# A change to a kernel

A Trainium2 kernel in raw Bass. Each change is traced through the code before it is run; then its result is given, and at the end why.

## The inputs

From the reference program:

~~~python
kernel_name = 'mk_adj_seq_d1_adj_512_59c920'
~~~

The reference program's inputs, by name, type and shape:

~~~text
x: float32 [128, 64, 512]
adj: bool [128, 64, 64]
L0_gnn_ln1_g: float32 [512]
L0_gnn_ln1_b: float32 [512]
L0_gnn_ln2_g: float32 [512]
L0_gnn_ln2_b: float32 [512]
L0_gnn_Wq: float32 [512, 512]
L0_gnn_bq: float32 [512]
L0_gnn_Wk: float32 [512, 512]
L0_gnn_bk: float32 [512]
L0_gnn_Wv: float32 [512, 512]
L0_gnn_bv: float32 [512]
L0_gnn_Wo: float32 [512, 512]
L0_gnn_bo: float32 [512]
L0_gnn_W1: float32 [512, 2048]
L0_gnn_b1: float32 [2048]
L0_gnn_W2: float32 [2048, 512]
L0_gnn_b2: float32 [512]
~~~

## The kernel

This version passes the check below. Parts that the changes do not touch are left out, as marked.

~~~python
import concourse.bass as bass
from concourse import mybir
from contextlib import ExitStack
def graph_layer(nc: bass.Bass, x, adj, ln1_g, ln1_b, ln2_g, ln2_b, Wq, bq, Wk, bk, Wv, bv, Wo, bo, W1, b1, W2, b2,
                out):
    fp32 = mybir.dt.float32
    f32r = mybir.dt.float32r
    u8 = mybir.dt.uint8
    ALU = mybir.AluOpType
    ACT = mybir.ActivationFunctionType
    AX = mybir.AxisListType
    GRAPHS, NODES, DIM = x.shape
    FF = W1.shape[1]
    HEADS, DH = 8, DIM // 8
    P = 128
# ... lines 16 to 18 left out
    QSCALE = float(DH) ** -0.5
    KC = DIM // P
    HP = HEADS // 2
    FC = FF // P
    GS = P // NODES
    SL = 4
    TOK = SL * P
    GT = TOK // NODES
    TILES = GRAPHS * NODES // TOK
    UNITS = 3 * KC
    Q0, K0, V0 = 0, KC, 2 * KC
# ... lines 30 to 40 left out
    with ctx:
        def keep(name, shape, dt=fp32):
            return ctx.enter_context(nc.sbuf_tensor(name, shape, dt))
        def sem(name):
            return ctx.enter_context(nc.semaphore(name))
        ident = keep("ident", [P, P])
        ones = keep("ones", [P, P])
        g1_col = keep("g1_col", [P, KC])
        b1n_col = keep("b1n_col", [P, KC])
        g2_col = keep("g2_col", [P, KC])
        b2n_col = keep("b2n_col", [P, KC])
        bq_col = keep("bq_col", [P, KC])
        bk_col = keep("bk_col", [P, KC])
        bv_col = keep("bv_col", [P, KC])
        bh_col = keep("bh_col", [P, FC])
        bo_row = keep("bo_row", [P, DIM])
# ... lines 57 to 70 left out
        def at(name, slot, shape, dt=fp32):
            return nc.alloc_sbuf_tensor_at(name, shape, dt, offset=base + int(slot * CH))
        wq_hi = at("wq_hi", 0, [P, KC, DIM], f32r)
        wq_lo = at("wq_lo", 4, [P, KC, DIM], f32r)
        wk_hi = at("wk_hi", 8, [P, KC, DIM], f32r)
        wk_lo = at("wk_lo", 12, [P, KC, DIM], f32r)
        wv_hi = at("wv_hi", 16, [P, KC, DIM], f32r)
        wv_lo = at("wv_lo", 20, [P, KC, DIM], f32r)
        zT_hi = [at(f"zT_hi{j}", 32 - 8 * j, [P, KC, TOK], f32r) for j in range(2)]
        zT_lo = [at(f"zT_lo{j}", 36 - 8 * j, [P, KC, TOK], f32r) for j in range(2)]
        wo_hi = at("wo_hi", 40, [P, KC, DIM], f32r)
        wo_lo = at("wo_lo", 44, [P, KC, DIM], f32r)
        qT = [at(f"qT{j}", 68 - 12 * j, [P, HP, TOK]) for j in range(2)]
        kT = [at(f"kT{j}", 72 - 12 * j, [P, HP, TOK]) for j in range(2)]
        v = [at(f"v{j}", 76 - 12 * j, [P, SL, DIM]) for j in range(2)]
        xs = at("xs", 80, [P, SL, DIM])
        z = at("z", 84, [P, 2, DIM])
# ... lines 88 to 102 stand in the diff
                at("raw1_3", 36, [P, FF])]
        off1 = at("off1", 97, [P, DIM])
        w2_hi = at("w2_hi", 32, [P, FC, DIM], f32r)
        w2_lo = at("w2_lo", 48, [P, FC, DIM], f32r)
        yT_hi = [at(f"yT_hi{j}", 68 + 8 * j, [P, KC, TOK], f32r) for j in range(2)]
        yT_lo = [at(f"yT_lo{j}", 72 - 8 * j, [P, KC, TOK], f32r) for j in range(2)]
        ys = [at("ys0", 80, [P, SL, DIM]), at("ys1", 86, [P, SL, DIM])]
# ... lines 110 to 112 left out
        raw2 = at("raw2", 96, [P, 2, DIM])
        def bank(name, shape):
            return ctx.enter_context(nc.psum_tensor(name, shape, fp32))
        ps_unit = [bank(f"ps_unit{j}", [P, DIM]) for j in range(2)]
        ps_zT = bank("ps_zT", [P, KC, P])
# ... lines 118 to 123 stand in the diff
        ident_set = sem("ident_set")
        cols_loaded = sem("cols_loaded")
        rows_loaded = sem("rows_loaded")
        raw_loaded = [sem(f"raw_loaded{m}") for m in range(4)]
        w_hi_ready = sem("w_hi_ready")
        w_ready = sem("w_ready")
        bias_mm = sem("bias_mm")
        bias_ready = sem("bias_ready")
# ... lines 132 to 134 left out
        bq_added = sem("bq_added")
# ... lines 136 to 138 left out
        mask_ready = sem("mask_ready")
# ... lines 140 to 147 left out
        unit_done = sem("unit_done")
        unit_out = sem("unit_out")
        s_done = sem("s_done")
# ... lines 151 to 160 left out
        oT_hi_ready = sem("oT_hi_ready")
        oT_ready = sem("oT_ready")
        o_done = sem("o_done")
        xr_ready = sem("xr_ready")
        x1_ready = sem("x1_ready")
        x1_stored = [sem(f"x1_stored{t}") for t in range(SL)]
# ... lines 167 to 172 stand in the diff
        w1_bias_ready = sem("w1_bias_ready")
        raw2_loaded = [sem(f"raw2_loaded{j}") for j in range(2)]
        w2_hi_ready = sem("w2_hi_ready")
        w2_ready = sem("w2_ready")
        y_loaded = [[sem(f"y_loaded{j}_{t}") for t in range(SL)] for j in range(2)]
# ... lines 178 to 189 left out
        LN2 = TILES * SL
        @block.sync
        def _(sp):
            def load_x(i, t):
                if not (isinstance(i, int) and i < 1):
                    sp.wait_ge(z_ready, 4 * (i - 1) + t + 1)
                sp.dma_start(xs[:, t, :], x_v[i, t, :, :]).then_inc(x_loaded[t], 16)
            def load_xr(i, t):
                if not first(i):
                    sp.wait_ge(x1_stored[t], 16 * i)
                sp.dma_start(xr[:, t, :], x_v[i, t, :, :]).then_inc(xr_loaded[t], 16)
# ... lines 201 to 204 left out
            def store_x1(i, t):
                sp.wait_ge(x1_ready, 4 * i + t + 1)
                sp.dma_start(x1_v[i, t, :, :], xr[:, t, :]).then_inc(x1_stored[t], 16)
            for t in range(SL):
                load_x(0, t)
            for c, dst in ((ln1_g, g1_col), (ln1_b, b1n_col), (bq, bq_col), (bk, bk_col), (bv, bv_col)):
                sp.dma_start(dst[:, :], c).then_inc(cols_loaded, 16)
            for m, w in enumerate((Wq, Wk, Wv, Wo)):
                sp.dma_start(raw[m][:, :, :], chunked(w)).then_inc(raw_loaded[m], 16)
            for c, dst in ((ln2_g, g2_col), (ln2_b, b2n_col), (b1, bh_col)):
                sp.dma_start(dst[:, :], c).then_inc(rows_loaded, 16)
            for c, dst in ((bo, bo_row), (b2, by_row)):
                sp.dma_start(dst[:, :], row(c)).then_inc(rows_loaded, 16)
# ... lines 218 to 225 left out
            def attention_tile(i, j, more=True, next_x=True):
                sp.wait_ge(mask_ready, i + 1)
                for t in range(SL):
                    if next_x:
                        load_x(i + 3, t)
                    store_x1(i, t)
                    if more and t:
                        load_xr(i + 1, t - 1)
                if more:
                    load_xr(i + 1, SL - 1)
                if next_x or (isinstance(i, int) and i + 2 < TILES):
                    load_adj(i + 2, j)
            w1_v = W1.rearrange("(c p) n -> c p n", p=P)
            def load_raw1(c):
                sp.dma_start(raw1[c][:, :], w1_v[c, :, :]).then_inc(raw1_loaded[c], 16)
            def load_y(i, j, t):
                if isinstance(i, int) and i < 2:
                    sp.wait_ge(x1_stored[t], 16 * (i + 1))
                    if i == 0:
                        sp.wait_ge(z_ready, LN2)
                else:
                    sp.wait_ge(out_stored[t], 16 * (i - 1))
                sp.dma_start(ys[j][:, t, :], x1_v[i, t, :, :]).then_inc(y_loaded[j][t], 16)
# ... lines 249 to 253 left out
            sp.wait_ge(w_ready, 4 * KC)
            sp.wait_ge(off_ready, 4)
# ... lines 256 to 258 left out
            sp.wait_ge(unit_done, UNITS * (TILES - 1))
# ... lines 260 to 263 left out
            attention_tile(TILES - 2, 0, next_x=False)
            for t in range(SL):
                store_x1(TILES - 1, t)
            for t in range(SL):
                sp.wait_ge(x1_stored[t], 16 * TILES)
            w2_v = W2.rearrange("(c p) n -> c p n", p=P)
            def load_raw2(c):
# ... lines 271 to 277 stand in the diff
            for t in range(SL):
                load_y(1, 1, t)
            for c in range(2, FC):
                load_raw2(c)
            def store_out(i, j, t):
                sp.wait_ge(out_ready, 4 * i + t + 1)
                sp.dma_start(out_v[i, t, :, :], ys[j][:, t, :]).then_inc(out_stored[t], 16)
# ... lines 285 to 296 left out
            for t in range(SL):
                sp.wait_ge(out_stored[t], 16 * TILES)
        @block.gpsimd
        def _(pool):
# ... lines 301 to 303 left out
            pool.memset(ones[:, :], 1.0).then_inc(ident_set, 1)
# ... lines 305 to 307 left out
            def add_chunks(m):
                pool.wait_ge(prod_ready, KC * (m + 1))
                pool.tensor_tensor(prod[:, 0:2, :], prod[:, 0:2, :], prod[:, 2:4, :], ALU.add).then_inc(prod_halved, 1)
                pool.wait_ge(prod_halved, m + 1)
                pool.tensor_tensor(off[:, m, :], prod[:, 0, :], prod[:, 1, :], ALU.add).then_inc(off_ready, 1)
            def norm_power(m, slot):
                pool.wait_ge(moments_ready, m + 1)
                pool.tensor_tensor(var_eps[:, slot, :], moments[:, slot, 1:2], eps[:, :], ALU.add)\
                    .then_inc(vareps_ready, 1)
                pool.wait_ge(vareps_ready, m + 1)
                pool.tensor_tensor(rstd[:, slot, :], var_eps[:, slot, :], neg_half[:, :], ALU.pow)\
                    .then_inc(rstd_ready, 1)
            def add_bias(i, t):
                pool.wait_ge(xr_loaded[t], 16 * (i + 1))
# ... lines 322 to 331 stand in the diff
                    if t < norms:
                        norm_power(4 * (i + 2) + t + 1, (t + 1) % 2)
                    add_bias(i, t)
            with pool.Fori(0, (TILES - 4) // 2) as pair:
                i = 2 * pair
                attention_tile(i)
                attention_tile(i + 1)
            attention_tile(TILES - 4)
            attention_tile(TILES - 3, norms=SL - 1)
            attention_tile(TILES - 2, norms=0)
            def norm_rows(m, i, j, t):
                norm_power(LN2 + m, t % 2)
# ... lines 344 to 352 stand in the diff
                i = 2 * pair
                for j in range(2):
                    for t in range(SL):
                        norm_rows(4 * (i + j) + t, i + j, j, t)
        @block.scalar
        def _(act):
            def cut_hi(w_hi, m, c, g):
                act.activation(w_hi[:, c, :], raw[m][:, c, :], ACT.Copy, scale=g).then_inc(w_hi_ready, 1)
            def out_zT(m, src, hi, t):
                act.wait_ge(zT_done, m + 1)
                act.activation(hi[:, :, t * P:(t + 1) * P], src[:, :, :], ACT.Copy).then_inc(zT_hi_ready, 1)
            def out_unit(i, j, u):
                act.wait_ge(unit_done, UNITS * i + u + 1)
                ps = ps_unit[u % 2]
                if u < K0:
                    ins = act.activation(qT[j][:, u, :], ps[:, :], ACT.Identity, bias=bq_col[:, u:u + 1],
                                         scale=QSCALE)
                elif u < V0:
                    c = u - K0
                    ins = act.activation(kT[j][:, c, :], ps[:, :], ACT.Identity, bias=bk_col[:, c:c + 1])
                else:
                    ins = act.activation(v[j][:, u - V0, :], ps[:, :], ACT.Copy)
                ins.then_inc(unit_out, 1)
            def out_pT(n):
                act.wait_ge(pT_done, n + 1)
                act.activation(probsT[:, :, :], ps_pT[:, :, :], ACT.Copy).then_inc(pT_ready, 1)
            def out_o(n):
                act.wait_ge(pv_done, n + 1)
                for g in range(GS):
                    act.activation(oT_hi[:, :, g * NODES:(g + 1) * NODES],
                                   ps_o[g][:, 0:HP * NODES].rearrange("p (h q) -> p h q", q=NODES), ACT.Copy)\
                       .then_inc(oT_hi_ready, 1)
# ... lines 385 to 393 stand in the diff
                    act.wait_ge(raw_loaded[m], 16)
                cut_hi((wq_hi, wk_hi, wv_hi, wo_hi)[m], m, c, g1_col[:, c:c + 1] if m < 3 else 1.0)
            def weigh(m):
                if m:
                    act.wait_ge(off_ready, m)
# ... lines 399 to 426 stand in the diff
                    if project:
                        out_unit(i + 1, 1 - j, 3 * t)
                    out_o(n)
                    if project or t < SL - 1:
                        exps(n + 1)
                    if project:
                        out_unit(i + 1, 1 - j, 3 * t + 1)
                    if norm:
# ... lines 435 to 440 stand in the diff
                   .then_inc(w1_hi_ready, 1)
            with act.Fori(0, (TILES - 2) // 2) as pair:
# ... lines 443 to 459 stand in the diff
            def gelu(n, c, s):
                act.wait_ge(h_done, n + 1)
                if not (isinstance(n, int) and n < 2):
                    act.wait_ge(h_parts_ready, n - 1)
                act.activation(h[:, s, :], ps_unit[s][:, :], ACT.Gelu, bias=bh_col[:, c:c + 1]).then_inc(h_ready, 1)
            act.wait_ge(o_done, SL * TILES)
            act.wait_ge(w1_ready, KC)
            cut_w2(0)
            act.wait_ge(w1_bias_ready, 1)
# ... lines 469 to 486 left out
        def _(dve):
            def cut_lo(w_hi, w_lo, m, c, g, n):
                dve.wait_ge(w_hi_ready, n + 1)
                dve.scalar_tensor_tensor(out=w_lo[:, c, :], in0=raw[m][:, c, :], scalar=g,
                                         in1=w_hi[:, c, :].bitcast(fp32), op0=ALU.mult, op1=ALU.subtract)\
                   .then_inc(w_ready, 1)
            def row_stats(m, s, rows, behind=None):
                dve.bn_stats(stats[:, s, :], rows).then_inc(stats_ready, 1)
                dve.wait_ge(stats_ready, m + 1)
                if behind is not None:
                    behind()
                dve.bn_aggr(moments[:, s, :], stats[:, s, :]).then_inc(moments_ready, 1)
            def stats_x(i, t, behind=None):
                dve.wait_ge(x_loaded[t], 16 * (i + 1))
                row_stats(4 * i + t, t % 2, xs[:, t, :], behind)
            def normalise(m, s, rows, alternate=False):
                dve.wait_ge(rstd_ready, m + 1)
                if not (isinstance(m, int) and m < 2):
                    dve.wait_ge(zT_done, m - 1 if alternate else m)
                dve.tensor_scalar(z[:, s if alternate else 0, :], rows, moments[:, s, 0:1], rstd[:, s, 0:1], ALU.subtract, ALU.mult)\
                   .then_inc(z_ready, 1)
            def turn(m):
                dve.wait_ge(z_ready, m + 1)
                rows = z[:, 0, :].rearrange("p (c f) -> p c f", f=P)
                for a in range(0, P, 32):
                    for b in range(0, P, 32):
                        ins = dve.transpose(zT[b:b + 32, :, a:a + 32], rows[a:a + 32, :, b:b + 32])
                ins.then_inc(zT_done, 1)
            def lo_zT(m, src, hi, lo, t):
                dve.wait_ge(zT_hi_ready, m + 1)
                cols = slice(t * P, (t + 1) * P)
                dve.tensor_tensor(lo[:, :, cols], src[:, :, :], hi[:, :, cols].bitcast(fp32), ALU.subtract)\
                   .then_inc(zT_ready, 1)
            def make_mask(i, j):
                if isinstance(i, int):
                    dve.wait_ge(adj_loaded[j], 32 * (i // 2 + 1))
                else:
                    dve.wait_ge(adj_loaded[j], 16 * (i - j) + 32)
                dve.tensor_scalar(mask[:, j, :, :], adj_b[:, j, :, :], KEEP, NEG, ALU.mult, ALU.add)\
                   .then_inc(mask_ready, 1)
            def softmax_front(n, i, j, t):
                dve.wait_ge(s_done, n + 1)
                dve.wait_ge(mask_ready, i + 1)
                m = mask[:, j, GS * t:GS * (t + 1), :].rearrange("p (a g) k -> p a g k", a=1)\
                    .to_broadcast([P, HP, GS, NODES])
                dve.tensor_tensor(probs[:, :, :, :], ps_s[:, :, :, :], m, ALU.min).then_inc(masked, 1)
                dve.wait_ge(masked, n + 1)
                p3 = probs[:, :, :, :].rearrange("p h g k -> p (h g) k")
                dve.tensor_reduce(rowmax[:, :], p3, AX.X, ALU.max).then_inc(rowmax_ready, 1)
                dve.wait_ge(rowmax_ready, n + 1)
                dve.tensor_tensor(p3, p3, spread(rowmax), ALU.subtract).then_inc(shifted, 1)
            def spread(rows):
                return rows[:, :].rearrange("p (h a) -> p h a", a=1).to_broadcast([P, GS * HP, NODES])
            def softmax_back(n):
                dve.wait_ge(exp_ready, n + 1)
                p3 = probs[:, :, :, :].rearrange("p h g k -> p (h g) k")
                dve.tensor_reduce(rowsum[:, :], p3, AX.X, ALU.add).then_inc(rowsum_ready, 1)
                dve.wait_ge(rowsum_ready, n + 1)
                dve.reciprocal(rowrec[:, :], rowsum[:, :]).then_inc(rowrec_ready, 1)
                dve.wait_ge(rowrec_ready, n + 1)
                dve.tensor_tensor(p3, p3, spread(rowrec), ALU.mult).then_inc(probs_ready, 1)
            def lo_o(n):
                for g in range(GS):
                    dve.wait_ge(oT_hi_ready, 2 * n + g + 1)
                    cols = slice(g * NODES, (g + 1) * NODES)
                    ins = dve.tensor_tensor(oT_lo[:, :, cols],
                                            ps_o[g][:, 0:HP * NODES].rearrange("p (h q) -> p h q", q=NODES),
                                            oT_hi[:, :, cols].bitcast(fp32), ALU.subtract)
                ins.then_inc(oT_ready, 1)
            def residual(n, t):
# ... lines 557 to 562 stand in the diff
                normalise(t, t % 2, xs[:, t, :], alternate=True)
                if t + 2 < SL:
# ... lines 565 to 606 stand in the diff
                dve.tensor_scalar(off1[:, :], raw1[0][:, quarter], b2n_col[:, 0:1], None, ALU.mult)\
                   .then_inc(off1_step, 1)
                for c in range(1, KC):
                    dve.wait_ge(off1_step, (KC - 1) * t + c)
                    dve.scalar_tensor_tensor(out=off1[:, :], in0=raw1[c][:, quarter], scalar=b2n_col[:, c:c + 1],
                                             in1=off1[:, :], op0=ALU.mult, op1=ALU.add)\
                       .then_inc(off1_ready if c == KC - 1 else off1_step, 1)
            def attention_tile(i, j, project=True, norm=True, more_rows=True, w1_bias=False):
                for t in range(SL):
                    n = 4 * i + t
                    if norm:
                        def rows_now():
                            normalise(n + 2 * SL, t % 2, xs[:, t, :])
                        if t < SL - 1:
                            stats_x(i + 2, t + 1, rows_now)
                        elif more_rows:
                            stats_x(i + 3, 0, rows_now)
# ... lines 624 to 629 stand in the diff
                        else:
                            make_mask(i + 1, 1 - j)
                            softmax_front(n + 1, i + 1, 1 - j, 0)
# ... lines 633 to 642 stand in the diff
                attention_tile(i, 0)
                attention_tile(i + 1, 1)
# ... lines 645 to 659 stand in the diff
                                         in1=w1_hi[:, c, :].bitcast(fp32), op0=ALU.mult, op1=ALU.subtract)\
# ... lines 661 to 679 stand in the diff
                   .then_inc(w2_ready, 1)
            def cut_h(i, c, s):
                n = FC * i + c
                dve.wait_ge(h_ready, n + 1)
                if c == 1 and not first(i):
                    dve.wait_ge(acc_done, SL * i)
                elif c >= 2 or not first(i):
                    dve.wait_ge(mlp_done, (FC - 1) * i + max(c - 1, 0))
# ... lines 688 to 691 left out
            def finish(i, j, t):
                dve.wait_ge(acc_done, 4 * i + t + 1)
                dve.wait_ge(yb_ready, 4 * i + t + 1)
                dve.tensor_tensor(ys[j][:, t, :], ps_acc[t], ys[j][:, t, :], ALU.add).then_inc(out_ready, 1)
# ... lines 696 to 732 left out
        def _(pe):
# ... lines 734 to 737 left out
            def transpose_rows(m, s):
                pe.wait_ge(z_ready, m + 1)
                if not (isinstance(m, int) and m < 1):
                    pe.wait_ge(zT_ready, m)
                for c in range(KC):
                    ins = pe.transpose(ps_zT[:, c, :], z[:, s, c * P:(c + 1) * P], ident[:, :])
                ins.then_inc(zT_done, 1)
            def unit(i, j, u, behind=None):
                if u == 0:
                    pe.wait_ge(zT_ready, 4 * (i + 1))
                if not (isinstance(i, int) and UNITS * i + u < 2):
                    pe.wait_ge(unit_out, UNITS * i + u - 1)
                ps = ps_unit[u % 2][:, :]
                for c in range(KC):
                    if c == KC - 1 and behind is not None:
                        behind()
                    if u < V0:
                        hi, lo = (wq_hi, wq_lo) if u < K0 else (wk_hi, wk_lo)
                        cols = slice(u % KC * P, (u % KC + 1) * P)
                        ins = three(ps, hi[:, c, cols], lo[:, c, cols], zT_hi[j][:, c, :], zT_lo[j][:, c, :],
                                    c == 0, c == KC - 1)
                    else:
                        rows = slice((u - V0) * P, (u - V0 + 1) * P)
                        ins = three(ps, zT_hi[j][:, c, rows], zT_lo[j][:, c, rows], wv_hi[:, c, :], wv_lo[:, c, :],
                                    c == 0, c == KC - 1)
                ins.then_inc(unit_done, 1)
            def await_scores(n, i, t):
                if t == 0:
                    pe.wait_ge(unit_out, UNITS * i + V0)
                if not (isinstance(n, int) and n < 1):
                    pe.wait_ge(masked, n)
            def scores(n, j, t):
                for g in range(GS):
                    tokens = slice((GS * t + g) * NODES, (GS * t + g + 1) * NODES)
                    for hp in range(HP):
                        for e in range(2):
                            rows = slice(e * DH, (e + 1) * DH)
                            ins = pe.matmul(ps_s[rows, hp, g, :], qT[j][rows, hp, tokens], kT[j][rows, hp, tokens],
                                            start=True, stop=True)
                ins.then_inc(s_done, 1)
            def transpose_probs(n):
                pe.wait_ge(probs_ready, n + 1)
                for hp in range(HP):
                    ins = pe.transpose(ps_pT[:, hp, :], probs[:, hp, :, :].rearrange("p g k -> p (g k)"), ident[:, :])
                ins.then_inc(pT_done, 1)
            def await_attend(n, i, t):
                if t == 0:
                    pe.wait_ge(unit_out, UNITS * (i + 1))
                pe.wait_ge(pT_ready, n + 1)
            def attend(n, j, t):
                for g in range(GS):
                    rows = slice(g * NODES, (g + 1) * NODES)
                    for e in range(2):
                        for hp in range(HP):
                            head = 2 * hp + e
                            ins = pe.matmul(ps_o[g][e * DH:(e + 1) * DH, hp * NODES:(hp + 1) * NODES],
                                            v[j][rows, t, head * DH:(head + 1) * DH],
                                            probsT[rows, hp, e * NODES:(e + 1) * NODES], start=True, stop=True)
                ins.then_inc(pv_done, 1)
            def project_out(n):
                pe.wait_ge(oT_ready, n + 1)
                if not (isinstance(n, int) and n < 1):
                    pe.wait_ge(x1_ready, n)
                for c in range(KC):
                    ins = three(ps_x1[:, :], oT_hi[:, c, :], oT_lo[:, c, :], wo_hi[:, c, :], wo_lo[:, c, :],
                                c == 0, c == KC - 1)
                ins.then_inc(o_done, 1)
            def bias_column(m, dst):
                pe.wait_ge(off_ready, m + 1)
                for o in range(KC):
                    ins = pe.matmul(dst[:, o:o + 1], off[:, m, o * P:(o + 1) * P], ones[:, 0:1], start=True,
                                    stop=True)
                ins.then_inc(bias_mm, 1)
            pe.wait_ge(ident_set, 5)
            for t in range(SL):
                transpose_rows(t, t % 2)
            for u in range(UNITS):
# ... lines 815 to 826 stand in the diff
                    scores(0, 0, 0)
                if u == UNITS - 1:
                    pe.wait_ge(off_ready, 4)
                    pe.matmul(ps_x1[:, :], ones[:, :], off[:, 3, :], start=True, stop=True).then_inc(bias_mm, 1)
            pe.wait_ge(bias_ready, 4)
            pe.wait_ge(w_ready, 4 * KC)
            def attention_tile(i, j, project=True, w1_bias=False, y_rows=False):
                for t in range(SL):
                    n = 4 * i + t
                    def awaits():
                        if t < SL - 1:
                            await_scores(n + 1, i, t + 1)
                        elif project:
                            await_scores(n + 1, i + 1, 0)
                        await_attend(n, i, t)
                    transpose_probs(n)
                    if project:
                        unit(i + 1, 1 - j, 3 * t, awaits)
                    elif t < SL - 1:
                        await_scores(n + 1, i, t + 1)
                    if t < SL - 1:
                        scores(n + 1, j, t + 1)
                    elif project:
                        scores(n + 1, 1 - j, 0)
                    if not project:
                        await_attend(n, i, t)
                    attend(n, j, t)
# ... lines 854 to 868 stand in the diff
                i = 2 * pair
# ... lines 870 to 876 stand in the diff
                    pe.wait_ge(h_ready, n - 1)
                cols = slice(c * P, (c + 1) * P)
                for k in range(KC):
                    ins = three(ps_unit[s][:, :], w1_hi[:, k, cols], w1_lo[:, k, cols], yT_hi[j][:, k, :],
                                yT_lo[j][:, k, :], k == 0, k == KC - 1)
                ins.then_inc(h_done, 1)
            def down(i, n, c, s, weights):
# ... lines 884 to 886 left out
                for t in range(SL):
# ... lines 888 to 890 left out
                    ins = three(ps_acc[t], h_hi[:, s, rows], h_lo[:, s, rows], w2_hi[:, c, :], w2_lo[:, c, :],
                                c == 0, c == FC - 1)
                    if c == FC - 1:
                        ins.then_inc(acc_done, 1)
                if c < FC - 1:
                    ins.then_inc(mlp_done, 1)
            pe.wait_ge(zT_ready, LN2 + SL)
            pe.wait_ge(w1_ready, KC)
            hidden(0, 0, 0, 0)
            hidden(1, 1, 0, 1)
            def mlp_tile(i, j, ahead=True, weights=False):
                for c in range(FC):
                    if c + 2 < FC:
                        hidden(FC * i + c + 2, c + 2, j, c % 2)
                    elif ahead:
                        if c + 2 == FC:
                            pe.wait_ge(zT_ready, LN2 + 4 * (i + 2))
# ... lines 908 to 937 left out
~~~

## The check

Each version is built for the chip and then run in the instruction-level simulator with its race detector on. The run must end, and the outputs must be finite and agree with the reference within bounds. A version can fail by a data race, a semaphore race, a deadlock, NaN or inf, wrong values, a read of memory that it has not written, or a refusal by the build. The simulator fills memory that was never written with NaN and refuses most reads of bytes that still belong to an earlier tile.

## Change 1, to the kernel above

~~~diff
--- before.py
+++ after.py
@@ -88,15 +88,15 @@
         zT = at("zT", 85, [P, KC, P])
         xr = at("xr", 86, [P, SL, DIM])
         probs = at("probs", 90, [P, HP, GS, NODES])
-        probsT = at("probsT", 91, [P, HP, P])
-        oT_hi = at("oT_hi", 92, [P, HP, P], f32r)
-        oT_lo = at("oT_lo", 93, [P, HP, P], f32r)
-        mask = at("mask", 94, [P, 2, GT, NODES])
-        adj_b = at("adj_b", 96, [P, 2, GT, NODES], u8)
+        mask = at("mask", 91, [P, 2, GT, NODES])
+        adj_b = at("adj_b", 93, [P, 2, GT, NODES], u8)
+        probsT = at("probsT", 94, [P, HP, P])
+        oT_hi = at("oT_hi", 95, [P, HP, P], f32r)
+        oT_lo = at("oT_lo", 96, [P, HP, P], f32r)
         raw = [at("raw_q", 48, [P, KC, DIM]), at("raw_k", 52, [P, KC, DIM]), at("raw_v", 56, [P, KC, DIM]),
                at("raw_o", 60, [P, KC, DIM])]
         off = at("off", 64, [P, 4, DIM])
-        prod = at("prod", 90, [P, KC, DIM])
+        prod = at("prod", 94, [P, KC, DIM])
         w1_hi = at("w1_hi", 0, [P, KC, FF], f32r)
         w1_lo = at("w1_lo", 16, [P, KC, FF], f32r)
         raw1 = [at("raw1_0", 48, [P, FF]), at("raw1_1", 52, [P, FF]), at("raw1_2", 32, [P, FF]),
@@ -118,6 +118,7 @@
         ps_s = bank("ps_s", [P, HP, GS, NODES])
         ps_pT = bank("ps_pT", [P, HP, P])
         ps_o = [bank(f"ps_o{g}", [P, DIM]) for g in range(GS)]
+        ps_b1 = ps_o[0][:, HP * NODES:HP * NODES + FC]
         ps_x1 = bank("ps_x1", [P, DIM])
         ps_acc = [ps_s[:, :, :, :].rearrange("p a b c -> p (a b c)"), ps_pT[:, :, :].rearrange("p a b -> p (a b)"),
                   ps_o[0][:, :], ps_o[1][:, :]]
@@ -167,6 +168,7 @@
         raw1_loaded = [sem(f"raw1_loaded{c}") for c in range(KC)]
         off1_step = sem("off1_step")
         off1_ready = sem("off1_ready")
+        w1_scaled = sem("w1_scaled")
         w1_hi_ready = sem("w1_hi_ready")
         w1_ready = sem("w1_ready")
         w1_bias_mm = sem("w1_bias_mm")
@@ -271,7 +273,6 @@
                 if c >= 2:
                     sp.wait_ge(w2_ready, c - 1)
                 sp.dma_start(raw2[:, c % 2, :], w2_v[c, :, :]).then_inc(raw2_loaded[c % 2], 16)
-            sp.wait_ge(mask_ready, TILES)
             sp.wait_ge(w1_bias_mm, 4)
             for c in range(2):
                 load_raw2(c)
@@ -322,10 +323,15 @@
                 pool.tensor_tensor(xr[:, t, :], xr[:, t, :], bo_row[:, :], ALU.add).then_inc(xr_ready, 1)
             for m in range(SL):
                 norm_power(m, m % 2)
-            for m in range(4):
-                add_chunks(m)
-            for m in range(SL, 2 * SL + 1):
-                norm_power(m, m % 2)
+            add_chunks(0)
+            add_chunks(1)
+            norm_power(SL, 0)
+            norm_power(SL + 1, 1)
+            add_chunks(2)
+            norm_power(SL + 2, 0)
+            norm_power(SL + 3, 1)
+            add_chunks(3)
+            norm_power(2 * SL, 0)
             pool.wait_ge(bias_ready, 4)
             def attention_tile(i, norms=SL):
                 for t in range(SL):
@@ -344,9 +350,15 @@
                 pool.wait_ge(z_ready, LN2 + m + 1)
                 pool.tensor_tensor(ys[j][:, t, :], ys[j][:, t, :], by_row[:, :], ALU.add).then_inc(yb_ready, 1)
             pool.wait_ge(rows_loaded, 16 * 5)
-            for t in range(SL):
+            norm_rows(0, 0, 0, 0)
+            for t in range(SL - 1):
                 add_bias(TILES - 1, t)
-                norm_rows(t, 0, 0, t)
+                if t == SL - 2:
+                    add_bias(TILES - 1, SL - 1)
+                norm_rows(t + 1, 0, 0, t + 1)
+            pool.wait_ge(w1_hi_ready, KC)
+            pool.tensor_tensor(w1_lo[:, KC - 1, :], raw1[KC - 1][:, :], w1_hi[:, KC - 1, :].bitcast(fp32), ALU.subtract)\
+                .then_inc(w1_ready, 1)
             for t in range(SL):
                 norm_rows(4 + t, 1, 1, t)
             with pool.Fori(1, TILES // 2) as pair:
@@ -385,9 +397,6 @@
             def exps(n):
                 act.wait_ge(shifted, n + 1)
                 act.activation(probs[:, :, :, :], probs[:, :, :, :], ACT.Exp).then_inc(exp_ready, 1)
-            for t in range(SL):
-                out_zT(t, ps_zT, zT_hi[0], t)
-            act.wait_ge(cols_loaded, 16 * 5)
             def cut(k):
                 m, c = k // KC, k % KC
                 if c == 0:
@@ -399,28 +408,34 @@
                 for c in range(KC):
                     act.activation(prod[:, c, :], raw[m][:, c, :], ACT.Copy,
                                    scale=(b1n_col if m < 3 else bv_col)[:, c:c + 1]).then_inc(prod_ready, 1)
-            for k in range(2 * KC):
+            for t in range(SL):
+                out_zT(t, ps_zT, zT_hi[0], t)
+                if t == 0:
+                    act.wait_ge(cols_loaded, 16 * 5)
+                cut(t)
+            weigh(0)
+            for k in range(KC, 2 * KC):
                 cut(k)
-                if k == KC - 1:
-                    weigh(0)
             weigh(1)
             for u in range(UNITS):
                 if u == 0 or u == K0:
                     act.wait_ge(bias_ready, 1 + u // KC)
                 out_unit(0, 0, u)
-                if u < 2 * KC:
+                if u >= 7 and u < 7 + SL:
+                    out_zT(u - 7 + SL, ps_zT, zT_hi[1], u - 7)
+                if u < 4:
                     cut(2 * KC + u)
                 if u == 2:
-                    act.wait_ge(raw_loaded[2], 16)
                     weigh(2)
-                if u == 7:
+                if 4 <= u < 6:
+                    cut(2 * u + 4)
+                    cut(2 * u + 5)
+                if u == 6:
                     act.wait_ge(bias_ready, 3)
                     weigh(3)
-                if u >= V0:
-                    out_zT(SL + u - V0, zT, zT_hi[1], u - V0)
             exps(0)
             act.wait_ge(bias_ready, 4)
-            def attention_tile(i, j, project=True, norm=True):
+            def attention_tile(i, j, project=True, norm=True, weights=False):
                 for t in range(SL):
                     n = 4 * i + t
                     out_pT(n)
@@ -435,6 +450,13 @@
                         out_zT(n + 2 * SL, zT, zT_hi[j], t)
                     if project:
                         out_unit(i + 1, 1 - j, 3 * t + 2)
+                    if weights and t == 2:
+                        act.wait_ge(unit_done, UNITS * (i + 1) + K0)
+                        cut_w1(0)
+                    if weights and t == 3:
+                        cut_w1(1)
+                        act.wait_ge(unit_done, UNITS * (i + 1) + V0)
+                        cut_w1(2)
             def cut_w1(c):
                 act.wait_ge(raw1_loaded[c], 16)
                 act.activation(w1_hi[:, c, :], raw1[c][:, :], ACT.Copy, scale=g2_col[:, c:c + 1])\
@@ -443,17 +465,23 @@
                 i = 2 * pair
                 attention_tile(i, 0)
                 attention_tile(i + 1, 1)
-            attention_tile(TILES - 2, 0, norm=False)
             act.wait_ge(rows_loaded, 16 * 5)
-            act.wait_ge(unit_done, UNITS * TILES)
+            attention_tile(TILES - 2, 0, norm=False, weights=True)
+            act.wait_ge(s_done, SL * (TILES - 1))
+            out_zT(LN2, ps_zT, yT_hi[0], 0)
             for t in range(SL):
                 n = 4 * (TILES - 1) + t
                 out_pT(n)
                 out_o(n)
                 if t < SL - 1:
                     exps(n + 1)
-                out_zT(LN2 + t, ps_zT, yT_hi[0], t)
-                cut_w1(t)
+                    out_zT(LN2 + t + 1, ps_zT, yT_hi[0], t + 1)
+                if t == 0:
+                    act.wait_ge(off1_ready, 4)
+                    act.activation(raw1[KC - 1][:, :], raw1[KC - 1][:, :], ACT.Copy, scale=g2_col[:, KC - 1:KC])\
+                       .then_inc(w1_scaled, 1)
+                    act.wait_ge(w1_scaled, 1)
+                    act.activation(w1_hi[:, KC - 1, :], raw1[KC - 1][:, :], ACT.Copy).then_inc(w1_hi_ready, 1)
             def cut_w2(c):
                 act.wait_ge(raw2_loaded[c % 2], 16 * (c // 2 + 1))
                 act.activation(w2_hi[:, c, :], raw2[:, c % 2, :], ACT.Copy).then_inc(w2_hi_ready, 1)
@@ -557,6 +585,15 @@
                 dve.wait_ge(o_done, n + 1)
                 dve.wait_ge(xr_ready, n + 1)
                 dve.tensor_tensor(xr[:, t, :], ps_x1[:, :], xr[:, t, :], ALU.add).then_inc(x1_ready, 1)
+            def cut(k):
+                m, c = k // KC, k % KC
+                hi, lo = ((wq_hi, wq_lo), (wk_hi, wk_lo), (wv_hi, wv_lo), (wo_hi, wo_lo))[m]
+                if c == 0:
+                    dve.wait_ge(raw_loaded[m], 16)
+                cut_lo(hi, lo, m, c, g1_col[:, c:c + 1] if m < 3 else 1.0, k)
+            def add_bias(m, col, ps):
+                dve.wait_ge(bias_mm, m + 1)
+                return dve.tensor_tensor(col[:, :], ps, col[:, :], ALU.add)
             stats_x(0, 0)
             stats_x(0, 1)
             for t in range(SL):
@@ -565,42 +602,49 @@
                     stats_x(0, t + 2)
                 if t:
                     lo_zT(t - 1, ps_zT, zT_hi[0], zT_lo[0], t - 1)
+                if t == 1:
+                    dve.wait_ge(cols_loaded, 16 * 5)
+                if 0 < t < SL - 1:
+                    cut(t - 1)
+            cut(2)
             lo_zT(SL - 1, ps_zT, zT_hi[0], zT_lo[0], SL - 1)
-            dve.wait_ge(cols_loaded, 16 * 5)
-            for k in range(4 * KC):
-                m, c = k // KC, k % KC
-                if c == 0:
-                    dve.wait_ge(raw_loaded[m], 16)
-                hi, lo = ((wq_hi, wq_lo), (wk_hi, wk_lo), (wv_hi, wv_lo), (wo_hi, wo_lo))[m]
-                cut_lo(hi, lo, m, c, g1_col[:, c:c + 1] if m < 3 else 1.0, k)
-                if k == 2 * KC - 1:
-                    dve.wait_ge(bias_mm, 1)
-                    dve.tensor_tensor(bq_col[:, :], ps_s[:, 0, 0, 0:KC], bq_col[:, :], ALU.add)\
-                       .then_inc(bq_added, 1)
-                    dve.wait_ge(bq_added, 1)
-                    dve.tensor_scalar(bq_col[:, :], bq_col[:, :], QSCALE, None, ALU.mult).then_inc(bias_ready, 1)
-                    dve.wait_ge(bias_mm, 2)
-                    dve.tensor_tensor(bk_col[:, :], ps_pT[:, 0, 0:KC], bk_col[:, :], ALU.add).then_inc(bias_ready, 1)
-                if k == 3 * KC - 1:
-                    dve.wait_ge(bias_mm, 3)
-                    dve.tensor_tensor(bv_col[:, :], ps_o[0][:, 0:KC], bv_col[:, :], ALU.add)\
-                       .then_inc(bias_ready, 1)
+            for k in range(3, 2 * KC):
+                cut(k)
+            add_bias(0, bq_col, ps_s[:, 0, 0, 0:KC]).then_inc(bq_added, 1)
+            dve.wait_ge(bq_added, 1)
+            dve.tensor_scalar(bq_col[:, :], bq_col[:, :], QSCALE, None, ALU.mult).then_inc(bias_ready, 1)
+            add_bias(1, bk_col, ps_pT[:, 0, 0:KC]).then_inc(bias_ready, 1)
             stats_x(1, 0)
-            for t in range(SL):
-                if t < SL - 1:
-                    stats_x(1, t + 1)
+            stats_x(1, 1)
+            for k in range(2 * KC, 3 * KC):
+                cut(k)
+            for t in range(SL):
+                normalise(SL + t, t % 2, xs[:, t, :], alternate=True)
+                if t + 2 < SL:
+                    stats_x(1, t + 2)
+                if t == 1:
+                    add_bias(2, bv_col, ps_o[0][:, 0:KC]).then_inc(bias_ready, 1)
+                    for k in range(3 * KC, 4 * KC):
+                        cut(k)
+                if t == 3:
+                    make_mask(0, 0)
+                    softmax_front(0, 0, 0, 0)
+                if t:
+                    lo_zT(SL + t - 1, ps_zT, zT_hi[1], zT_lo[1], t - 1)
+            softmax_back(0)
+            stats_x(2, 0)
+            lo_zT(2 * SL - 1, ps_zT, zT_hi[1], zT_lo[1], SL - 1)
+            dve.wait_ge(rows_loaded, 16 * 5)
+            add_bias(3, bo_row, ps_x1[:, :]).then_inc(bias_ready, 1)
+            def stats_y(i, j, t, behind=None):
+                if isinstance(i, int):
+                    dve.wait_ge(y_loaded[j][t], 16 * (i // 2 + 1))
                 else:
-                    stats_x(2, 0)
-                normalise(SL + t, t % 2, xs[:, t, :])
-                turn(SL + t)
-                lo_zT(SL + t, zT, zT_hi[1], zT_lo[1], t)
-            make_mask(0, 0)
-            softmax_front(0, 0, 0, 0)
-            softmax_back(0)
-            dve.wait_ge(rows_loaded, 16 * 5)
-            dve.wait_ge(bias_mm, 4)
-            dve.tensor_tensor(bo_row[:, :], ps_x1[:, :], bo_row[:, :], ALU.add).then_inc(bias_ready, 1)
+                    dve.wait_ge(y_loaded[j][t], 8 * (i - j) + 16)
+                row_stats(LN2 + 4 * i + t, t % 2, ys[j][:, t, :], behind)
             def weigh_w1(t):
+                for c in range(KC):
+                    dve.wait_ge(raw1_loaded[c], 16)
                 if t:
                     dve.wait_ge(w1_bias_mm, t)
                 quarter = slice(t * DIM, (t + 1) * DIM)
@@ -624,6 +668,9 @@
                         else:
                             rows_now()
                         turn(n + 2 * SL)
+                    if w1_bias and t == SL - 1:
+                        stats_y(0, 0, 0)
+                        normalise(LN2, 0, ys[0][:, 0, :], alternate=True)
                     if project or t < SL - 1:
                         if t < SL - 1:
                             softmax_front(n + 1, i, j, t + 1)
@@ -633,10 +680,12 @@
                     lo_o(n)
                     if project or t < SL - 1:
                         softmax_back(n + 1)
+                    if w1_bias:
+                        weigh_w1(t)
                     if norm:
                         lo_zT(n + 2 * SL, zT, zT_hi[j], zT_lo[j], t)
-                    if w1_bias:
-                        weigh_w1(t)
+                    if w1_bias and t == SL - 1:
+                        lo_zT(LN2, ps_zT, yT_hi[0], yT_lo[0], 0)
                     residual(n, t)
             with dve.Fori(0, (TILES - 4) // 2) as pair:
                 i = 2 * pair
@@ -645,15 +694,7 @@
             attention_tile(TILES - 4, 0)
             attention_tile(TILES - 3, 1, more_rows=False)
             dve.wait_ge(rows_loaded, 16 * 5)
-            for c in range(KC):
-                dve.wait_ge(raw1_loaded[c], 16)
             attention_tile(TILES - 2, 0, norm=False, w1_bias=True)
-            def stats_y(i, j, t, behind=None):
-                if isinstance(i, int):
-                    dve.wait_ge(y_loaded[j][t], 16 * (i // 2 + 1))
-                else:
-                    dve.wait_ge(y_loaded[j][t], 8 * (i - j) + 16)
-                row_stats(LN2 + 4 * i + t, t % 2, ys[j][:, t, :], behind)
             def cut_w1(c):
                 dve.wait_ge(w1_hi_ready, c + 1)
                 dve.scalar_tensor_tensor(out=w1_lo[:, c, :], in0=raw1[c][:, :], scalar=g2_col[:, c:c + 1],
@@ -661,19 +702,24 @@
                    .then_inc(w1_ready, 1)
             last = TILES - 1
             dve.wait_ge(w1_bias_mm, 4)
-            dve.tensor_tensor(bh_col[:, :], ps_zT[:, 0, 0:FC], bh_col[:, :], ALU.add).then_inc(w1_bias_ready, 1)
+            dve.tensor_tensor(bh_col[:, :], ps_b1[:, :], bh_col[:, :], ALU.add).then_inc(w1_bias_ready, 1)
+            dve.wait_ge(unit_done, UNITS * TILES)
             for t in range(SL):
                 n = 4 * last + t
-                stats_y(0, 0, t)
                 if t < SL - 1:
                     softmax_front(n + 1, last, last % 2, t + 1)
-                normalise(LN2 + t, t % 2, ys[0][:, t, :], alternate=True)
-                lo_o(n)
+                    lo_o(n)
+                    softmax_back(n + 1)
+                    stats_y(0, 0, t + 1)
+                    normalise(LN2 + t + 1, (t + 1) % 2, ys[0][:, t + 1, :], alternate=True)
+                else:
+                    cut_w1(2)
+                    lo_o(n)
+                if t < 2:
+                    cut_w1(t)
                 if t < SL - 1:
-                    softmax_back(n + 1)
-                lo_zT(LN2 + t, ps_zT, yT_hi[0], yT_lo[0], t)
+                    lo_zT(LN2 + t + 1, ps_zT, yT_hi[0], yT_lo[0], t + 1)
                 residual(n, t)
-                cut_w1(t)
             def cut_w2(c):
                 dve.wait_ge(w2_hi_ready, c + 1)
                 dve.tensor_tensor(w2_lo[:, c, :], raw2[:, c % 2, :], w2_hi[:, c, :].bitcast(fp32), ALU.subtract)\
@@ -815,12 +861,14 @@
                 if u % KC == 0:
                     pe.wait_ge(w_ready, KC * (u // KC + 1))
                 unit(0, 0, u)
-                if u == 0:
+                if u == 1:
                     bias_column(0, ps_s[:, 0, 0, :])
-                if u == 1:
+                if u == 3:
                     bias_column(1, ps_pT[:, 0, :])
-                if u == 5:
+                if u == 6:
                     bias_column(2, ps_o[0])
+                if 7 <= u < 7 + SL:
+                    transpose_rows(SL + u - 7, (u - 7) % 2)
                 if u == 8:
                     pe.wait_ge(bias_ready, 1)
                     await_scores(0, 0, 0)
@@ -854,15 +902,17 @@
                     if project:
                         unit(i + 1, 1 - j, 3 * t + 1)
                         unit(i + 1, 1 - j, 3 * t + 2)
-                    if w1_bias:
-                        bias_w1(t)
-                    if y_rows:
-                        transpose_rows(LN2 + t, t % 2)
+                    if w1_bias and t:
+                        bias_w1(t - 1)
+                    if w1_bias and t == SL - 1:
+                        transpose_rows(LN2, 0)
                     project_out(n)
+                    if y_rows and t < SL - 1:
+                        transpose_rows(LN2 + t + 1, (t + 1) % 2)
             def bias_w1(t):
                 pe.wait_ge(off1_ready, t + 1)
                 for f in range(KC):
-                    ins = pe.matmul(ps_zT[:, 0, KC * t + f:KC * t + f + 1], off1[:, f * P:(f + 1) * P], ones[:, 0:1],
+                    ins = pe.matmul(ps_b1[:, KC * t + f:KC * t + f + 1], off1[:, f * P:(f + 1) * P], ones[:, 0:1],
                                     start=True, stop=True)
                 ins.then_inc(w1_bias_mm, 1)
             with pe.Fori(0, (TILES - 2) // 2) as pair:
@@ -870,7 +920,7 @@
                 attention_tile(i, 0)
                 attention_tile(i + 1, 1)
             attention_tile(TILES - 2, 0, w1_bias=True)
-            pe.wait_ge(w1_bias_ready, 1)
+            bias_w1(SL - 1)
             attention_tile(TILES - 1, 1, project=False, y_rows=True)
             def hidden(n, c, j, s):
                 if not (isinstance(n, int) and n < 2):
~~~

### Trace

1. The hunks in order.
- H1: `mask` moves to slots 91-92, `adj_b` to 93, `probsT` to 94, `oT_hi` to 95, `oT_lo` to 96, `prod` to 94-97.
- H2: `ps_b1` is columns 256-271 of `ps_o[0]`.
- H3: new semaphore `w1_scaled`.
- H4: SP drops `wait_ge(mask_ready, TILES)` before `load_raw2`.
- H5: Pool interleaves `add_chunks` and `norm_power`.
- H6: Pool moves `norm_rows` one row ahead and writes `w1_lo[:, 3, :]`.
- H7-H8: the ACT prologue is reordered; tile 1 is read from `ps_zT`.
- H9-H10: ACT `cut_w1(0..2)` moves into tile TILES-2; `raw1[3]` is scaled in place.
- H11-H12: the DVE prologue is reordered; `make_mask(0, 0)` comes earlier.
- H13-H16: DVE tail; y row 0 earlier, `weigh_w1` waits for `raw1_loaded`, `bh_col` reads `ps_b1`.
- H17-H19: PE moves `bias_column`, `transpose_rows` and `bias_w1`, and drops `wait_ge(w1_bias_ready, 1)`.

2. Sizes. DIM=512 gives KC=4, HP=4, DH=64; `FC = 16` follows from `w1_hi` filling 16 slots; GS=2, NODES=64. A slot is 2 KiB. `mask` takes 2·8·64·4 = 4096 bytes, two slots. `prod` ends at 97, where `off1` already stood, so the space does not grow.

3. `prod` against `probsT`, `oT_hi`, `oT_lo`. The first `out_pT(0)` follows ACT's `wait_ge(bias_ready, 4)`. That count comes from `add_bias(3)`, behind `bias_mm` 4, behind PE's `wait_ge(off_ready, 4)`. `prod` is dead by then. `mask` and `adj_b` no longer overlap `prod`, so the early `make_mask(0, 0)` is clear of it.

4. H4: can `load_raw2` (slots 96-97) overwrite `oT_lo`, now in slot 96? SP runs `store_x1(TILES - 1, t)` for all t before it, and the last waits for `x1_ready` 4·TILES. That comes from `residual`, behind `o_done`, the last reader of `oT_lo`. `off1` in 97 is covered by `wait_ge(w1_bias_mm, 4)`. The dropped wait guarded `adj_b`, which has left slot 96.

5. Prologue, rows 0-3. DVE `cut(0)` at t=1 needs `w_hi_ready` 1 from ACT `cut(0)`, after `out_zT(0)`. `cut(1)` at t=2 needs ACT past `out_zT(1)`, which needs PE `transpose_rows(1)` and `zT_ready` 1 from `lo_zT(0)` at t=1. `cut(2)` follows `lo_zT(1)` and `lo_zT(2)`. Every wait has an earlier producer.

6. Prologue, biases. ACT waits `bias_ready` 1 at u=0. PE `bias_column(0)` now follows `unit(0,0,1)`; units 0 and 1 skip the `unit_out` wait, so `bias_mm` 1 arrives. `add_bias(1)` needs `bias_column(1)` after unit 3, needing `unit_out` 2 and `off_ready` 2. `add_chunks(1)` precedes `norm_power(SL, 0)` on Pool, so it does not wait on `stats_x(1, 0)`. ACT `weigh(2)` at u=2 waits `off_ready` 2; its dropped `raw_loaded[2]` wait is repeated inside `cut(8)` at u=0. The cuts at u=4,5 are 12,13,14,15, in counting order.

7. Pool order. `norm_power(4)`, `(5)` need `stats_x(1,0)`, `(1,1)`; `add_chunks(2)` needs only ACT u=2. `norm_power(6)`, `(7)` need `stats_x(1,2)` at t=0 and `stats_x(1,3)` at t=1. At t=1 `add_bias(2)` needs `bias_column(2)` after unit 6, needing `off_ready` 3, given before `norm_power(6)`. `add_chunks(3)` needs `weigh(3)` at ACT u=6, behind `bias_ready` 3. No cycle forms.

8. Moments slot reuse. `stats_x(1, t+2)` follows `normalise(4+t)` on DVE, with the `stats_ready` wait between; rows 0-3 use this order unchanged. `rstd` slot 0 is rewritten by `norm_power(6)` behind `moments_ready` 7, from the `bn_aggr` after `normalise(4)`. `stats_x(2, 0)` follows `normalise(6)` with many waits between.

9. Transposes 4-7. PE does row 4 after unit 7, row 5 after unit 8 (waits `zT_ready` 5 from `lo_zT(4)` at DVE t=1, behind ACT u=7), then `scores(0,0,0)`. DVE t=2: `normalise(6)` needs `zT_done` 5, present. t=3: `normalise(7)` needs `zT_done` 6, present; `softmax_front(0)` needs `s_done` 1 from u=8. Row 7 at u=10 waits `zT_ready` 7 from `lo_zT(6)` after `softmax_front`, whose needs are met. `softmax_back(0)` needs `exps(0)` after ACT u=11, and unit 11 follows row 7; that is met. Afterwards `normalise(8)` waits `zT_done` 8 before writing `z[:, 0]`. `zT_hi[1]` slots 24-31 hold nothing else live in the printed lines.

10. y row 0 in tile TILES-2. `load_y(0, 0, t)` is not printed near `load_y(1, 1, t)`; its position on SP is left out. `normalise(LN2, ...)` waits `zT_done` LN2-1 only and writes `z[:, 0]`, last read by `turn(LN2-1)` on DVE a tile earlier, with many waits between. PE `transpose_rows(LN2, 0)` waits `zT_ready` LN2. DVE t=3 needs Pool `norm_rows(0)`, after `add_bias(TILES-2, 3)`, which needs only the xr load.

11. `yT_hi[0]` is slot 68, aliasing `qT[0]`; `yT_lo[0]` is 72, `kT[0]`. ACT writes after `wait_ge(s_done, SL*(TILES-1))`, the last scores on j=0. DVE `lo_zT` inherits this through `zT_hi_ready`. Closed.

12. `cut_w1` against the QKV weights. `w1_hi[:, c]` covers slots 4c..4c+3: `wq_hi`, `wq_lo`, `wk_hi`, `wv`-free `wk_lo` for c=3. Chunks 0 and 1 follow `unit_done` ≥ UNITS·(TILES-1)+4, all Q units; chunk 2 follows +8. At t=2 ACT has already seen unit 8. `w1_lo` 16-23 (`wv`) follows DVE's `wait_ge(unit_done, UNITS * TILES)`; Pool's chunk 3 (28-31, `zT_lo[1]`) follows `w1_hi_ready` 4, after ACT's last `out_unit`. `w1_ready` is raised by DVE and Pool, but the printed waits are for the full 4. DVE `cut_w1(2)` waits 3, all from ACT in order. The in-place scale follows `off1_ready` 4, the last `weigh_w1` read.

13. `ps_b1` shares the bank of `ps_o[0]`. The Trainium skill, page "PSUM — Partial Sum Buffer", states that two engines on one bank and quadrant collide even at disjoint columns. Take `bias_w1(t-1)` at trip t. PE runs `attend(n)`, then units 3t+1 and 3t+2, then the bias. Unit 3t+2 waits `unit_out` 3t+1, i.e. `out_unit(3t)`, which ACT issues before `out_o(n)`. So nothing printed orders the bias after `out_o(n)`. The other wait is `off1_ready` t, from `weigh_w1(t-1)`, after `lo_o(n-1)` and before `lo_o(n)`. `oT_ready` n+1 is awaited only in `project_out(n)`, after the bias. For t=1, PE writes columns 256-259 of the bank while ACT `out_o(n)` and DVE `lo_o(n)` read columns 0-255 unordered. In time, two units of twelve matmuls may outlast those reads, but no semaphore says so.

14. The rest of `ps_b1`. `bias_w1(3)` follows `project_out`, behind `oT_ready`, and is ordered. DVE's read precedes `softmax_back(n+1)` of the last tile but `attend(4·(TILES-1))` needs only `pT_ready` from probabilities finished earlier; with `wait_ge(w1_bias_ready, 1)` gone, PE's `attend` write into `ps_o[0]` is unordered against the `bh_col` read, a second conflict. Accumulation bits do no harm: each matmul has `start=True, stop=True` and data stays.

15. Weighing. No deadlock or count error appears in the printed lines. The first fault is the bank conflict of step 13 in tile TILES-2 at t=1, with step 14 behind it. The bytes are disjoint, so detection rests on bank-level checking, which the check names. The forecast is a data race.

Verdict before the run: it fails with a data race (chance of passing: 30 in 100).

### Result

The version failed with a data race.

~~~text
PsumBankConflict: PSUM bank conflict (core 0): PE WRITE(ps_o0) and the earlier DVE READ(ps_o0) both use PSUM bank 5, partitions 0-31, and nothing orders them: the earlier instruction is DVE instruction #1715 and engine PE is only synchronized with DVE instructions through #1710.
Prior Instruction I-2813 : DVE TensorTensor wait:S[oT_hi_ready]>=115 out=[dt.float32r@oT_lo_76_set:[[512, 128], [128, 4], [1, 64]]] in=[dt.float32@ps_o0_set:[[512, 128], [1, 256]], dt.float32@oT_hi_75_set:[[512, 128], [128, 4], [1, 64]]] op=AluOpType.subtract 
Current Instruction I-5167 :  PE Matmult wait:S[off1_ready]>=1 out=[dt.float32@ps_o0_set+256:[[512, 128], [1, 1]]] in=[dt.float32@ones_set:[[128, 128], [1, 1]], dt.float32@off1_89_set:[[512, 128], [1, 128]]] start_tensor_calc=True stop_tensor_calc=True tile_size=(128, 128) tile_position=(0, 0) 
~~~

## Trying a fix

Step 13 found it: `oT_hi_ready` 115 marks the first `lo_o` read at n=57, and `off1_ready` 1 marks `bias_w1(0)`, both on `ps_o0`. The bias needs `oT_ready` n+1 first. Step 14's unordered `bh_col` read needs `w1_bias_ready` back, after `bias_w1(SL - 1)`.

~~~diff
--- before.py
+++ after.py
@@ -904,4 +904,5 @@
                         unit(i + 1, 1 - j, 3 * t + 2)
                     if w1_bias and t:
+                        pe.wait_ge(oT_ready, n + 1)
                         bias_w1(t - 1)
                     if w1_bias and t == SL - 1:
@@ -922,4 +923,5 @@
             attention_tile(TILES - 2, 0, w1_bias=True)
             bias_w1(SL - 1)
+            pe.wait_ge(w1_bias_ready, 1)
             attention_tile(TILES - 1, 1, project=False, y_rows=True)
             def hidden(n, c, j, s):
~~~

`oT_ready` n+1 follows both ACT and DVE reads of the bank, and `lo_o(n)` precedes `weigh_w1(t)`, so the new wait forms no cycle. `w1_bias_ready` depends on bias matmuls already issued, and holds the last tile's `attend` behind the `bh_col` read. No count or space changes. The remaining risk is a tail fault not yet reached, perhaps resting on left-out loads or on the reused slots; the printed orders there appear sound. Chance of passing: 86 in 100.

The patched version passed the check.

The run confirms that both added waits build, end without deadlock and leave no reported conflict; it was not run on a chip. The patch cures the fault. Neither wait was tested alone, so the run does not prove the `w1_bias_ready` one needed. In exchange, `bias_w1` and, at `t == SL - 1`, `transpose_rows(LN2, 0)` stand behind `lo_o(n)`, and the last tile's first `transpose_probs` and `scores` stand behind the `bh_col` read, though only its `attend` needs that.

## Why change 1 failed

The rule comes from the Trainium skill, "PSUM — Partial Sum Buffer": two engines on one bank and quadrant collide even at disjoint columns. Before the change `bias_w1` wrote `ps_zT`, another bank than the one `lo_o` reads, and PE waited for `w1_bias_ready` before the last tile. A chip would be harmed whenever the accesses overlap: that page reports status 1004 and wrong reads. Whether they overlap here is not run.

The trace in hindsight. Step 13 decided it, naming the bank, the pair, t=1 and the late `oT_ready` wait; the message confirms the bank, the DVE read of the pair and t=1, and shows that banks are checked; it does not mention the `oT_ready` wait, which the code shows. Step 15 is false in "which the check names": the check names data races, not PSUM banks.

Step 1 lists the new `raw1_loaded` waits of `weigh_w1` under H13-H16; they are added in H12.

Step 3 is false in "no longer overlap `prod`": before the change `prod` held slots 90-93, `mask` 94-95 and `adj_b` 96, so they did not overlap. The move takes `prod` off `probs` in slot 90, which the earlier `softmax_front(0, 0, 0, 0)` writes.

Step 9 is false in "`zT_hi[1]` slots 24-31": `zT_hi[1]` fills 24-27 and `zT_lo[1]` 28-31.

Step 14 is false in "needs only `pT_ready`": at t=0 `await_attend` also waits for `unit_out` at `UNITS * (i + 1)`. That count does not follow the `bh_col` read, so the finding stands; no run shows it, but the patched version adds the wait.

Step 2 inferred the slot size and `FC` from the layout. Step 10 rested on the left-out `load_y(0, 0, t)`.

To carry over. When a matmul output is moved into unused columns of a PSUM bank that other engines read or write, check each such matmul and each read of it for a semaphore chain against every other engine's access to that bank and quadrant, not just against the same columns.
